# A change to a kernel

A Trainium2 kernel in raw Bass. Each change is traced through the code before it is run; then its result is given, and at the end why.

## The inputs

From the reference program:

~~~python
kernel_name = 'mk_gps_d1_gnn_r32_8f5331'
~~~

The reference program's inputs, by name, type and shape:

~~~text
x: float32 [3125, 256]
src: int32 [53125]
dst: int32 [53125]
L0_gnn_W_qkv: float32 [256, 768]
L0_gnn_b_qkv: float32 [768]
L0_gnn_W_out: float32 [512, 256]
L0_gnn_b_out: float32 [256]
L0_mix_Wq: float32 [256, 256]
L0_mix_bq: float32 [256]
L0_mix_Wk: float32 [256, 256]
L0_mix_bk: float32 [256]
L0_mix_Wv: float32 [256, 256]
L0_mix_bv: float32 [256]
L0_mix_Wfc: float32 [256, 256]
L0_mix_bfc: float32 [256]
L0_ffn_gate_w: float32 [256, 8]
L0_ffn_gate_b: float32 [8]
L0_ffn_w1: float32 [8, 256, 1024]
L0_ffn_b1: float32 [8, 1024]
L0_ffn_w2: float32 [8, 1024, 256]
L0_ffn_b2: float32 [8, 256]
~~~

## The kernel

This version passes the check below. Parts that the changes do not touch are left out, as marked.

~~~python
from contextlib import ExitStack
import concourse.bass as bass
from concourse import mybir
F32 = mybir.dt.float32
F32R = mybir.dt.float32r
BF16 = mybir.dt.bfloat16
I32 = mybir.dt.int32
ALU = mybir.AluOpType
ACT = mybir.ActivationFunctionType
AX = mybir.AxisListType
P = 128
LN_EPS = 1e-5
# ... lines 13 to 15 left out
U = 20
KRING = U // 2
HOTS = U // 2
# ... lines 19 to 25 left out
        self.N, self.D = x.shape
# ... lines 27 to 31 left out
        self.KD = self.D // P
# ... lines 33 to 35 left out
        self.NP = self.NB + self.NB % 2
# ... lines 37 to 50 left out
    def __init__(self, eng, sem, start=0):
        self.eng, self.sem, self.n = eng, sem, start
# ... lines 53 to 58 left out
def gps_layer(nc, x, src, dst, W_qkv, b_qkv, W_out, b_out, Wq, bq, Wk, bk, Wv, bv, Wfc, bfc,
# ... lines 60 to 62 left out
    with top:
# ... lines 64 to 68 left out
        t = {
            "ident": keep("ident", [P, P]),
            "ident16": keep("ident16", [P, P], BF16),
# ... lines 72 to 79 left out
        t["x1"] = keep("x1", [P, z.NP + 1, z.D])
        t["stats2"] = keep("stats2", [P, z.NP, 6])
        with ExitStack() as first:
# ... lines 83 to 97 left out
            t["gram"] = sb("gram", [P, z.KD, z.D + 1])
            with ExitStack() as qs:
# ... lines 100 to 105 stand in the diff
                score_stage(nc, z, t, k_tab, v_tab, x_buf)
            sb, _, sem = allocators(nc, first)
# ... lines 108 to 115 left out
def project_stage(nc, z, t, x, src, dst, W_qkv, b_qkv, W_out, b_out, Wq, bq, Wk, bk, Wv, bv, Wfc, bfc,
                  k_tab):
    N, D, H, KD, NB, NP, NT, E = z.N, z.D, z.H, z.KD, z.NB, z.NP, z.NT, z.E
# ... lines 119 to 124 left out
    XT = ceil_div(NB - 1, XPARTS)
    with ExitStack() as st:
# ... lines 127 to 143 stand in the diff
        pack_rows = sb("pack_rows", [P, z.TG, P])
        dstT = sb("dstT", [P, TW])
# ... lines 146 to 162 left out
        inside = sb("inside", [P, z.SPAD])
        wk = sb("wk", [P, KD, D])
# ... lines 165 to 173 stand in the diff
        cleared, eyes, consts, selectors = sem("cleared"), sem("eyes"), sem("consts"), sem("selectors")
# ... lines 175 to 188 stand in the diff
                pool.memset(src_rows[:, :, :], 0).then_inc(cleared, 1)
                pool.memset(dst_rows[:, :, :], (1 << PACK_BITS) - 1).then_inc(cleared, 1)
                pool.memset(count[:, :], 0.0).then_inc(cleared, 1)
                for eye in (t["ident"], t["ident16"]):
                    pool.memset(eye[:, :], 0.0).then_inc(eyes, 1)
                pool.wait_ge(eyes, 2)
                for eye in (t["ident"], t["ident16"]):
# ... lines 196 to 199 left out
                pool.memset(xn[:, :, D:D + 2], 1.0).then_inc(consts, 1)
                pool.memset(t["ones"][:, :], 1.0).then_inc(consts, 1)
                pool.memset(zrow[:, :], 0.0).then_inc(consts, 1)
# ... lines 203 to 227 left out
                pool.tensor_scalar(var_eps[:, :], mv[:, :, 1], LN_EPS, None, ALU.add).then_inc(rooted, 1)
                pool.memset(minus_half[:, :], -0.5).then_inc(rooted, 1)
                pool.wait_ge(rooted, 2)
                pool.tensor_tensor(rstd[:, :], var_eps[:, :], minus_half[:, :], ALU.pow).then_inc(ln, 1)
                pool.sem_inc(q_split, 4)
                with pool.Fori(0, NP // 2) as i:
                    for j in range(2):
                        part = [t["q3"][:, bass.ds(i * (2 * 3 * D) + (3 * j + m) * D, D)] for m in range(3)]
                        pool.wait_ge(q_out, i * 4 + (2 * j + 2))
                        pool.sem_inc(passed, 1)
                        pool.tensor_tensor(q_rest[:, j, :], qf[:, j, :], part[0], ALU.subtract).then_inc(q_split, 1)
# ... lines 239 to 241 left out
                        pool.sem_inc(passed, 1)
                        pool.tensor_tensor(part[2], q_rest[:, j, :], part[1], ALU.subtract).then_inc(q_split, 1)
            @block.sync
            def _(sp):
# ... lines 246 to 260 left out
                with sp.Fori(0, NP // 2) as i:
                    for j in range(2):
# ... lines 263 to 266 left out
                        sp.sem_inc(k_free, 1)
            @block.scalar
            def _(act):
# ... lines 270 to 278 left out
                def copy_turned(tile, slot):
                    act.wait_ge(turned, tile + 1)
                    act.activation(xnT_now[:, slot, :, :], ps_T[:, slot, 0:KD * P].rearrange("p (k c) -> p k c", k=KD),
                                   ACT.Copy).then_inc(xnT_ready, 1)
                    act.activation(t["xnT"][:, :, bass.ds(tile * P, P)],
                                   ps_T[:, slot, 0:KD * P].rearrange("p (k c) -> p k c", k=KD),
                                   ACT.Copy).then_inc(xnT_ready, 1)
                act.sem_inc(xnT_ready, 1)
                for n, w_t in enumerate((t["wkT"], t["wvT"], t["wfcT"])):
                    act.wait_ge(w_turned, n + 1)
                    act.activation(w_t[:, :, :].rearrange("p k n -> p (k n)"), ps_qkv[:, 1, 1, :], ACT.Copy)\
                        .then_inc(w_copied, 1)
                act.wait_ge(consts, 2)
                for k in range(KD):
                    act.activation(t["bq_wide"][:, k, :], t["ones"][:, :], ACT.Copy, scale=bq_col[:, k:k + 1])\
                        .then_inc(w_copied, 1)
                copy_turned(0, 0)
                with act.Fori(0, NP // 2) as i:
                    for j in range(2):
                        tile = i * 2 + j
                        act.wait_ge(qkv_done, tile + 1)
                        copy_turned(tile + 1, (j + 1) % 2)
            @block.vector
            def _(dve):
                def normalise(tile, slot):
                    dve.tensor_scalar(xn[:, slot, 0:D], xt[:, bass.ds(tile, 1), :], mv[:, bass.ds(tile, 1), 0],
                                      rstd[:, bass.ds(tile, 1)], ALU.subtract, ALU.mult).then_inc(xn_ready, 1)
# ... lines 306 to 308 left out
                dve.scalar_tensor_tensor(out=pack_rows[:, :, :], in0=src_rows[:, :, :], scalar=float(1 << PACK_BITS),
                                         in1=dst_rows[:, :, :], op0=ALU.mult, op1=ALU.add).then_inc(tab_rows, 1)
# ... lines 311 to 322 left out
                for i in range(NP + 1):
                    dve.bn_aggr(mv[:, i, :], stats[:, i, :]).then_inc(ln, 1)
# ... lines 325 to 331 left out
                c.add(dve.tensor_tensor(pack_diff[:, LEFT:LEFT + TW - 1], packT[:, 0:TW - 1], packT[:, 1:TW],
                                        ALU.subtract))
# ... lines 334 to 349 left out
                c.add(dve.tensor_tensor(first_diag[:, :], first_step[:, :], t["ident"][:, 0:NP], ALU.mult))
# ... lines 351 to 357 left out
                dve.sem_inc(k_free, 2)
                dve.sem_inc(qkv_free, 3)
                base = c.n
                dve.wait_ge(w_in, 32)
# ... lines 362 to 368 stand in the diff
                                                 in1=pack_diff[:, bass.ds(LEFT - 1 - tile, z.SPAD)],
                                                 op0=ALU.is_ge, op1=ALU.mult).then_inc(tab, 1)
                        dve.wait_ge(tab, i * 4 + (base + 2 * j + 1))
                        dve.tensor_tensor(pack_step[:, :], pack_step[:, :], moved[:, :], ALU.add).then_inc(tab, 1)
                        dve.wait_ge(qkv_done, tile + 2)
                        dve.wait_ge(q_split, i * 6 + (3 * j + 1))
                        dve.wait_ge(k_free, tile + 1)
                        q16 = t["q3"][:, bass.ds(i * (2 * 3 * D) + 3 * j * D, D)]
                        for part, o, signal in ((0, qf[:, j, :], q_out), (0, q16, q_out),
                                                (1, k_out_sb[:, j, :], k_out)):
                            cols = slice(part * z.DH, (part + 1) * z.DH)
# ... lines 380 to 385 left out
                        dve.sem_inc(qkv_free, 1)
# ... lines 387 to 396 left out
                c.add(dve.scalar_tensor_tensor(out=t["dst_rel"][:, :], in0=win_f[:, :], scalar=-float(P),
                                               in1=dst_f[:, :], op0=ALU.mult, op1=ALU.add))
# ... lines 399 to 401 left out
                c.add(dve.scalar_tensor_tensor(out=inside[:, :], in0=t["dst_rel"][:, :], scalar=float(P),
                                               in1=inside[:, :], op0=ALU.is_lt, op1=ALU.mult))
                c.settle()
                c.add(dve.scalar_tensor_tensor(out=moved[:, :], in0=dst_f[:, :], scalar=1.0,
# ... lines 406 to 413 stand in the diff
                    pe.wait_ge(xn_ready, tile + 1)
                    for k in range(KD):
                        last = pe.transpose(ps_T[:, slot, k * P:(k + 1) * P], xn[:, slot, k * P:(k + 1) * P],
# ... lines 417 to 423 stand in the diff
                    for g in range(z.TG):
                        last = pe.transpose(ps_qkv[:, 0, r, g * P:(g + 1) * P], edge_rows[:, g, :], t["ident"][:, :])
                last.then_inc(tab_turned, 1)
                pe.wait_ge(mix_in, 16 * 11)
                for n, w_sb in enumerate((wk, wv, wfc)):
                    if n:
                        pe.wait_ge(w_copied, n)
# ... lines 431 to 434 left out
                    last.then_inc(w_turned, 1)
                pe.wait_ge(consts, 7 + P // z.DH)
                pe.wait_ge(tab, 3 + NB - 1)
                pe.matmul(ps_qkv[:, 1, 0, 0:NP], t["ones"][:, :], count[:, :], start=True, stop=True)\
                    .then_inc(tab_counted, 1)
# ... lines 440 to 458 stand in the diff
                            for k in range(KD):
                                qk_cols = wqkv[:, k, a * W3:(a + 1) * W3].rearrange(
                                    "p (h c) -> p h c", c=3 * z.DH)[:, :, 0:2 * z.DH]
                                last = pe.matmul(ps_qkv[:, j, a, 0:W2].rearrange("p (h c) -> p h c", c=2 * z.DH),
# ... lines 463 to 472 stand in the diff
    loops = ((0, NP // 2, True), (NP // 2, STEPS // U - NP // 2, False))
    assert NP // 2 < STEPS // U
    with ExitStack() as st:
        sb, ps, sem = allocators(nc, st)
        k_in = sb("k_in", [P, KRING, D])
        index = sb("index", [P, U], I32)
        hot = sb("hot", [P, HOTS, P], BF16)
        hotT = sb("hotT", [P, 4, P], BF16)
        prod = sb("prod", [P, 4, D])
# ... lines 482 to 488 stand in the diff
        staged, hot_ready, hot_turned, hotT_ready = (sem("staged"), sem("hot_ready"), sem("hot_turned"),
                                                     sem("hotT_ready"))
# ... lines 491 to 496 stand in the diff
            @block.sync
            def _(sp):
# ... lines 499 to 503 left out
                sp.sem_inc(v_free, 1)
                with sp.Fori(0, NP) as i:
                    sp.wait_ge(v_ready, i + 2)
                    sp.dma_start(v_tab[bass.ds(i * P, P), :], v_out[:, :]).then_inc(v_sent, 16)
                    sp.wait_ge(v_sent, i * 16 + 16)
                    sp.sem_inc(v_free, 1)
            @block.gpsimd
            def _(pool):
                pool.memset(zeros[:, :], 0.0).then_inc(zeroed, 1)
                with pool.Fori(0, STEPS // U) as i:
                    for j in range(U):
# ... lines 515 to 518 left out
                        pool.sem_inc(passed, 1)
                        pool.indirect_dma_start(k_in[:, r, :], None, k_tab,
                                                bass.IndirectOffsetOnAxis(ap=index[:, j:j + 1], axis=0))\
                            .then_inc(k_landed[r // 2], 16)
            @block.scalar
            def _(act):
                for first, count, with_v in loops:
                    at = first * U
                    with act.Fori(0, count) as i:
                        for j in range(U):
                            if with_v and j % HALF == 0:
                                tile = i * 2 + j // HALF
                                act.wait_ge(v_done, i * 2 + (j // HALF + 1))
                                act.activation(xT_v[:, :, :], t["xnT"][:, :, bass.ds(tile * P, P)],
                                               ACT.Copy).then_inc(x_copied, 1)
# ... lines 534 to 539 stand in the diff
                    dve.tensor_scalar(hot[:, slot, :], t["lane"][:, :], t["dst_rel"][:, bass.ds(s, 1)], None,
                                      ALU.is_equal).then_inc(hot_ready, 1)
                def stage_indices(column, s):
                    dve.tensor_copy(index[:, column:column + HALF], t["src_step"][:, bass.ds(s, HALF)])\
                        .then_inc(staged, 1)
                stage_indices(0, 0)
                stage_indices(HALF, HALF)
                dve.sem_inc(dot_done, KRING)
                dve.sem_inc(score_done, 4)
                dve.sem_inc(v_ready, 1)
# ... lines 550 to 552 left out
                for first, count, with_v in loops:
                    at = first * U
                    with dve.Fori(0, count) as i:
                        for j in range(0, U, 2):
                            r, a = j % KRING, j % 4
                            dve.wait_ge(q_ready, i * U + (at + j + 2))
                            dve.wait_ge(k_landed[r // 2], i * 64 + (64 * first + 32 * (j // KRING + 1)))
                            dve.wait_ge(score_done, i * U + (at + j + 2))
                            dve.tensor_tensor(prod[:, a:a + 2, :], k_in[:, r:r + 2, :], ps_q[:, a:a + 2, :],
                                              ALU.mult).then_inc(dot_done, 2)
                            for m in range(2):
                                one_hot(i * U + (at + j + m + AHEAD), (j + m + AHEAD) % HOTS)
                            dve.wait_ge(dot_done, i * U + (at + j + 2 + KRING))
                            dve.tensor_reduce(t["scores"][:, bass.ds(i * U + (at + j), 2), :],
                                              prod[:, a:a + 2, :].rearrange("p a (h c) -> p a h c", h=H),
# ... lines 568 to 573 stand in the diff
                                dve.wait_ge(v_free, i * 2 + (m + 1))
                                dve.tensor_tensor(v_out[:, :].rearrange("p (h c) -> p h c", h=H),
                                                  ps_v[:, 0:D].rearrange("p (h c) -> p h c", h=H),
                                                  t["bqkv"][:, :].rearrange("p (h c) -> p h c", h=H)[:, :, 2 * z.DH:],
                                                  ALU.add).then_inc(v_ready, 1)
            @block.tensor
            def _(pe):
                def turn(s, j):
# ... lines 582 to 587 stand in the diff
                    at = first * U
                    with pe.Fori(0, count) as i:
                        node_tile = load_windows(pe, t["window"], i, z.NB - 1, at)
                        for j in range(U):
                            turn(i * U + (at + j + 2), (j + 2) % U)
                            pe.wait_ge(hotT_ready, i * U + (at + j + 1))
                            pe.wait_ge(dot_done, i * U + (at + j + 1 + KRING - 4))
                            for m in range(3):
                                last = pe.matmul(ps_q[:, j % 4, :], hotT[:, j % 4, :],
                                                 t["q3"][:, bass.ds(node_tile[j] * (3 * D) + m * D, D)],
                                                 start=(m == 0), stop=(m == 2))
                            last.then_inc(q_ready, 1)
                            if with_v and j % HALF == 3:
                                m = j // HALF
                                pe.wait_ge(x_copied, i * 2 + (m + 1))
                                pe.wait_ge(v_ready, i * 2 + (m + 1))
                                for k in range(KD):
                                    v_cols = t["wqkv"][:, k, :].rearrange("p (h c) -> p h c", h=H)[:, :, 2 * z.DH:]
# ... lines 606 to 611 stand in the diff
    return [eng.snap(r, min_val=0, max_val=highest) for r in regs]
def softmax_stage(nc, z, t, v_tab):
    H, CJ, SPAD, D, KD, N = z.H, z.CJ, z.SPAD, z.D, z.KD, z.N
# ... lines 615 to 619 left out
    with ExitStack() as st:
        sb, ps, sem = allocators(nc, st)
# ... lines 622 to 624 left out
        S = sb("S", [P, L])
# ... lines 626 to 648 left out
        gram, rows = t["gram"], t["mix_rows"]
        ps_in = ps("ps_in", [P, 4, 512])
        ps_small = ps("ps_small", [P, 2, 512])
        ps_mix = ps("ps_mix", [P, KD, 512])
# ... lines 653 to 658 left out
        with nc.Block() as block:
# ... lines 660 to 740 left out
            def _(act):
                for n in range(2 * NG):
                    act.wait_ge(turned_in, n + 1)
                    g = n % NG
                    act.activation((keyT if n < NG else S)[:, g * GJ * P:(g + 1) * GJ * P], ps_in[:, n % 4, :],
                                   ACT.Copy, scale=1.0 if n < NG else COEF).then_inc(copied_in, 1)
                act.wait_ge(v, 3)
                act.activation(pen[:, :], starts[:, :], ACT.Copy, scale=-BIG).then_inc(act_done, 1)
                act.wait_ge(mix_pe, 1)
                act.activation(s_row[:, :], ps_mix[0:1, 0, 0:D], ACT.Copy).then_inc(mix_act, 1)
                act.activation(k_sum[:, :], ps_mix[0:1, 1, 0:D], ACT.Copy).then_inc(mix_act, 1)
                act.wait_ge(mix_pe, 2)
                act.activation(gk[:, :, :], ps_mix[:, :, 0:D], ACT.Copy).then_inc(mix_act, 1)
                act.wait_ge(mix_pe, 3)
                for k in range(KD):
                    act.activation(vk[:, k, :], ps_mix[:, k, k * P:(k + 1) * P], ACT.Copy).then_inc(mix_act, 1)
                for step, o in ((4, rfc), (5, t["mix_rhs"])):
                    act.wait_ge(mix_pe, step)
                    act.activation(o[:, :, :], ps_mix[:, :, 0:D], ACT.Copy).then_inc(mix_act, 1)
                act.wait_ge(mix_pe, 6)
                act.activation(t["out_bias"][:, :], ps_mix[:, 0, 0:D], ACT.Copy).then_inc(mix_act, 1)
# ... lines 762 to 766 left out
            def _(dve):
# ... lines 768 to 795 left out
                dve.sem_inc(swept, 1)
# ... lines 797 to 818 left out
                dve.sem_inc(swept, 1)
# ... lines 820 to 834 left out
                for g in range(NG):
                    cols = slice(g * GJ * P, (g + 1) * GJ * P)
                    dve.tensor_tensor(S[:, cols], S[:, cols], fwd[:, cols], ALU.subtract).then_inc(shifted, 1)
# ... lines 838 to 847 left out
def message_stage(nc, z, t, v_tab):
    D, H = z.D, z.H
    W = D + H
    HALF = U // 2
    ZSPLIT = z.NP // 2
    with ExitStack() as st:
        sb, ps, sem = allocators(nc, st)
        v_in, index, v_landed = t["v_in"], t["index_v"], t["v_landed"]
        hot = sb("hot_v", [P, 4, P])
# ... lines 857 to 859 left out
        staged, hot_ready, v_used, exp_ready = sem("staged_v"), sem("hot_v_ready"), sem("v_used"), sem("exp_ready")
# ... lines 861 to 863 left out
        with nc.Block() as block:
            @block.gpsimd
            def _(pool):
                pool.memset(t["acc"][:, ZSPLIT:, :], 0.0).then_inc(acc_zero_pool, 1)
                with pool.Fori(0, z.STEPS // U - 1) as i:
                    for j in range(U):
                        if j % HALF == 0:
                            pool.wait_ge(v_used, i * U + (j + HALF))
                            pool.wait_ge(staged, i * 2 + (j // HALF + 1))
                            pool.sem_inc(passed, 1)
# ... lines 874 to 879 left out
            def _(act):
# ... lines 881 to 883 left out
                def distances(s, slot):
                    for m in range(2):
                        act.activation(far[:, slot + m, :], t["lane"][:, :], ACT.Abs, scale=-1.0,
                                       bias=t["dst_rel"][:, bass.ds(s + m, 1)]).then_inc(far_ready, 1)
# ... lines 888 to 903 left out
            def _(dve):
                def weight(s, r, slot):
                    dve.tensor_tensor(weighted[:, slot:slot + 2, 0:D].rearrange("p a (h c) -> p a h c", h=H),
                                      v_in[:, r:r + 2, :].rearrange("p a (h c) -> p a h c", h=H),
                                      t["scores"][:, bass.ds(s, 2), :].unsqueeze(3)
                                      .to_broadcast([P, 2, H, z.DH]), ALU.mult).then_inc(v_used, 2)
                dve.sem_inc(added, 4)
# ... lines 911 to 915 left out
                with dve.Fori(0, z.STEPS // U) as i:
                    node_tile = load_windows(dve, t["window"], i, z.NB - 1)
                    for j in range(0, U, 2):
# ... lines 919 to 921 left out
                        if j % HALF == HALF - 2:
                            a = j + 2 - HALF
                            dve.tensor_copy(index[:, a:a + HALF],
                                            t["src_step"][:, bass.ds(i * U + (U + a), HALF)]).then_inc(staged, 1)
# ... lines 926 to 932 left out
            def _(pe):
                pe.sem_inc(summed, 1)
# ... lines 935 to 943 left out
def sublayer_stage(nc, z, t):
    D, H, KD, NB, NP, NT, N = z.D, z.H, z.KD, z.NB, z.NP, z.NT, z.N
    with ExitStack() as st:
        sb, ps, sem = allocators(nc, st)
# ... lines 948 to 957 left out
        msg_ready, turned, copied, out_done, evac = (sem("msg_ready"), sem("turned2"), sem("copied2"),
                                                     sem("out_done"), sem("evac2"))
        with nc.Block() as block:
            @block.scalar
            def _(act):
                def copy_turned(tile, slot):
                    act.wait_ge(turned, tile + 1)
                    act.activation(msgT[:, slot, :, :], ps_T[:, slot, 0:KD * P].rearrange("p (k c) -> p k c", k=KD),
                                   ACT.Copy).then_inc(copied, 1)
                    act.activation(xT_now[:, slot, :, :], t["xnT"][:, :, bass.ds(tile * P, P)],
                                   ACT.Copy).then_inc(copied, 1)
# ... lines 969 to 972 left out
            def _(dve):
# ... lines 974 to 976 left out
                def finish(i, j):
# ... lines 978 to 981 left out
                    rows = t["x1"][:, bass.ds(tile, 1), :]
                    dve.tensor_tensor(rows, rows, part[:, j, :].unsqueeze(1), ALU.add).then_inc(evac, 1)
                    dve.wait_ge(evac, i * 4 + (2 * j + 6))
                    dve.sem_inc(passed, 1)
                    dve.bn_stats(t["stats2"][:, bass.ds(tile, 1), :], rows).then_inc(ln2, 1)
                dve.sem_inc(evac, 4)
                with dve.Fori(0, NP // 2) as i:
# ... lines 989 to 991 left out
            def _(pool):
                def message(tile, slot):
                    pool.tensor_tensor(msg[:, slot, :].rearrange("p (h c) -> p h c", h=H),
                                       t["acc"][:, bass.ds(tile, 1), 0:D].rearrange("p a (h c) -> p (a h) c", h=H),
                                       rden[:, bass.ds(tile, 1), :].rearrange("p a h -> p (a h)").unsqueeze(2)
                                       .to_broadcast([P, H, z.DH]), ALU.mult).then_inc(msg_ready, 1)
# ... lines 998 to 1000 left out
                with pool.Fori(0, NP // 2 - 1) as i:
                    for j in range(2):
                        tile = i * 2 + j
                        pool.wait_ge(turned, tile + 1)
                        pool.sem_inc(passed_msg, 1)
                        message(tile + 2, j)
            @block.tensor
            def _(pe):
                def turn(tile, slot):
# ... lines 1010 to 1013 left out
                    last.then_inc(turned, 1)
# ... lines 1015 to 1028 left out
                with pe.Fori(0, NP // 2 - 1) as i:
                    for j in range(2):
                        tile_sum(i, j, True)
                for j in range(2):
                    tile_sum(NP // 2 - 1, j, j == 0)
# ... lines 1034 to 1039 stand in the diff
    FAR = 1 << 20
    with ExitStack() as st:
        sb, ps, sem = allocators(nc, st)
        h = sb("h", [P, NP, D])
        hT = sb("hT", [P, 2, 2 * KD, P])
        mv = sb("mv2", [P, NP, 2])
        rstd = sb("rstd2", [P, NP])
        var_eps = sb("var_eps2", [P, NP])
        minus_half = sb("minus_half2", [P, NP])
# ... lines 1049 to 1099 left out
        ready, small_in, ln2, rooted = sem("ready"), sem("small_in"), sem("ln2_aggr"), sem("rooted2")
        h_ready, turned, hT_ready, logit_done, logit_out = (
            sem("h_ready"), sem("turned3"), sem("hT_ready"), sem("logit_done"), sem("logit_out"))
# ... lines 1103 to 1116 left out
        with nc.Block() as block:
            @block.sync
            def _(sp):
                def load_w1(e):
                    sp.dma_start(w1_raw[:, :, :],
                                 w1[bass.ds(e, 1), :, :].rearrange("a (k p) f -> p (a k) f", p=P)).then_inc(w1_in, 16)
                def load_w2(e):
                    sp.dma_start(w2_raw[:, :, :],
                                 w2[bass.ds(e, 1), :, :].rearrange("a (k p) d -> p (a k) d", p=P)).then_inc(w2_in, 16)
                def load_b2(e, slot):
                    sp.dma_start(b2_wide[:, slot, :],
                                 b2[bass.ds(e, 1), :].rearrange("a d -> (a d)").partition_broadcast(P))\
                        .then_inc(b2_in[slot], 16)
                def load_rows(e, slot):
                    sp.dma_start(xb[:, slot, :, :],
                                 x_buf[bass.ds(e * CAP_ROWS, CAP_ROWS), :].rearrange("(c p) d -> p c d", p=P))\
                        .then_inc(xb_in[slot], 16)
                def store_rows(e, slot):
                    sp.dma_start(y_buf[bass.ds(e * CAP_ROWS, CAP_ROWS), :].rearrange("(c p) d -> p c d", p=P),
# ... lines 1136 to 1149 left out
                with sp.Fori(0, X // 2 - 1) as i:
                    for j in range(2):
# ... lines 1152 to 1161 left out
                        sp.sem_inc(y_free, 1)
# ... lines 1163 to 1167 left out
                for g, (a, b) in enumerate(groups):
                    b = min(b, NB - 1)
                    sp.wait_ge(x2_ready, g + 1)
                    if b > a:
                        sp.dma_start(out[a * P:b * P, :].rearrange("(n p) d -> p n d", p=P), t["x1"][:, a:b, :])\
                            .then_inc(out_sent, 16)
                sp.dma_start(out[(NB - 1) * P:N, :], t["x1"][0:NT, NB - 1, :]).then_inc(out_sent, 16)
                sp.wait_ge(out_sent, 16 * (ceil_div(NB - 1, YT) + 1))
            @block.gpsimd
            def _(pool):
                pool.memset(minus_half[:, :], -0.5).then_inc(rooted, 1)
# ... lines 1179 to 1185 stand in the diff
                pool.memset(hid[:, :, CAP:CAP_ROWS], 0.0).then_inc(ready, 1)
                pool.iota(lane_less[:, :], [[1, X]], base=-X, channel_multiplier=0,
# ... lines 1188 to 1194 left out
                pool.tensor_tensor(w1_lo[:, :, :], w1_raw[:, :, :], w1_hi[:, :, :], ALU.subtract).then_inc(w1_split, 1)
                pool.wait_ge(route_done, 1)
                for n in range(NB):
                    pool.indirect_dma_start(x_buf, bass.IndirectOffsetOnAxis(ap=to_row[:, n:n + 1], axis=0),
                                            h[:, n, :], None, bounds_check=X * CAP_ROWS - 1,
                                            oob_is_err=False).then_inc(scattered, 16)
                def low_w2(highs):
                    pool.wait_ge(w2_hi_ready, highs)
                    pool.tensor_tensor(w2_lo[:, :, :], w2_raw[:, :, :], w2_hi[:, :, :], ALU.subtract)\
                        .then_inc(w2_split, 1)
                with pool.Fori(0, X - 1) as i:
                    low_w2(i * 2 + 2)
                    pool.wait_ge(w1_hi_ready, i * 2 + 4)
                    pool.tensor_tensor(w1_lo[:, :, :], w1_raw[:, :, :], w1_hi[:, :, :], ALU.subtract)\
# ... lines 1209 to 1213 left out
                for n in range(NB):
                    pool.indirect_dma_start(h[:, n, :], None, y_buf,
                                            bass.IndirectOffsetOnAxis(ap=from_row[:, n:n + 1], axis=0))\
                        .then_inc(y_back[n // YT], 16)
            @block.scalar
            def _(act):
                def high_w1(half):
                    act.activation(w1_hi[:, half, :], w1_raw[:, half, :], ACT.Copy).then_inc(w1_hi_ready, 1)
                def high_w2(half):
                    chunks = slice(half * FT // 2, (half + 1) * FT // 2)
                    act.activation(w2_hi[:, chunks, :], w2_raw[:, chunks, :], ACT.Copy).then_inc(w2_hi_ready, 1)
                act.wait_ge(b1_turned, 1)
                act.activation(b1T[:, :], ps_y[:, 0, 0:X * FT], ACT.Copy).then_inc(b1_ready, 1)
                for pair in range(NP // 2):
                    act.wait_ge(turned, pair + 1)
                    act.activation(hT[:, pair % 2, :, :], ps_T[:, pair % 2, :].rearrange("p (k c) -> p k c", c=P),
                                   ACT.Copy).then_inc(hT_ready, 1)
# ... lines 1231 to 1235 left out
                def copy_rows(turns):
                    act.wait_ge(xb_turned, turns)
                    for k in range(KD):
                        act.activation(xbT_hi[:, k, :], ps_T[:, k, :], ACT.Copy).then_inc(xbT_hi_ready, 1)
                def hidden(i, j, more):
                    for f in range(FT):
# ... lines 1242 to 1244 left out
                        act.activation(hid[:, f % 2, 0:CAP], ps_h[:, f % 2, 0:CAP], ACT.Relu,
                                       bias=b1T[:, bass.ds(i * (2 * FT) + (j * FT + f), 1)]).then_inc(hid_ready, 1)
# ... lines 1247 to 1257 left out
                with act.Fori(0, X // 2 - 1) as i:
# ... lines 1259 to 1262 left out
                for g, (a, b) in enumerate(groups):
                    act.wait_ge(y_back[g], 16 * (b - a))
                    for n in range(a, b):
                        act.activation(h[:, n, :], h[:, n, :], ACT.Copy, scale=weight[:, n:n + 1]).then_inc(y_scaled, 1)
            @block.vector
            def _(dve):
                dve.sem_inc(y_ready, 1)
                for n in range(NP):
                    dve.bn_aggr(mv[:, n, :], t["stats2"][:, n, :]).then_inc(ln2, 1)
# ... lines 1272 to 1280 stand in the diff
                    .then_inc(logit_out, 1)
                dve.wait_ge(logit_out, 1)
# ... lines 1283 to 1290 left out
                dve.tensor_tensor(logits[:, :, :], logits[:, :, :], wide(top[:, :]), ALU.subtract).then_inc(exps, 1)
# ... lines 1292 to 1296 left out
                run(dve.tensor_tensor(is_top[:, :, :], is_top[:, :, :],
                                      lane_less[:, :].unsqueeze(1).to_broadcast([P, NP, X]), ALU.mult))
# ... lines 1299 to 1308 left out
                run(dve.tensor_tensor(running[:, :, :], running[:, :, :], tile_total[:, :, :], ALU.subtract))
                run(dve.tensor_tensor(rank[:, :, :], running[:, :, :],
                                      ps_s[:, 0, 0:NP * X].rearrange("p (t e) -> p t e", e=X), ALU.add))
                run(dve.tensor_tensor(rank[:, :, :], rank[:, :, :], chosen[:, :, :], ALU.mult))
                run(dve.tensor_reduce(pos[:, :], rank[:, :, :], AX.X, ALU.add))
                run(dve.tensor_scalar(kept[:, :], pos[:, :], float(CAP), None, ALU.is_le))
                run(dve.tensor_tensor(weight[:, :], prob[:, :], kept[:, :], ALU.mult))
                run(dve.tensor_scalar(dropped[:, :], dropped[:, :], 0.0, None, ALU.is_ge))
                run(dve.tensor_tensor(dropped[:, :], dropped[:, :], kept[:, :], ALU.is_ge))
                run(dve.tensor_scalar(first_row[:, :], choice[:, :], float(X), float(CAP_ROWS), ALU.add, ALU.mult))
                run(dve.tensor_scalar(pos_c[:, :], pos[:, :], float(CAP), -1.0, ALU.min, ALU.add))
                run(dve.tensor_tensor(row_f[:, 0, :], first_row[:, :], pos_c[:, :], ALU.add))
                run(dve.scalar_tensor_tensor(out=row_f[:, 1, :], in0=dropped[:, :], scalar=float(FAR),
                                             in1=row_f[:, 0, :], op0=ALU.mult, op1=ALU.add))
                run(dve.tensor_copy(from_row[:, :], row_f[:, 0, :]))
                run(dve.tensor_copy(to_row[:, :], row_f[:, 1, :]))
                dve.sem_inc(route_done, 1)
                dve.sem_inc(y_free, 2)
                def split_rows(done):
                    for k in range(KD):
                        dve.wait_ge(xbT_hi_ready, done + k + 1)
                        dve.tensor_tensor(xbT_lo[:, k, :], ps_T[:, k, :], xbT_hi[:, k, :], ALU.subtract)\
                            .then_inc(xbT_lo_ready, 1)
                def expert(i, j, more):
                    for f in range(FT):
# ... lines 1334 to 1337 left out
                        dve.tensor_tensor(hid_lo[:, f, :], hid[:, f % 2, :], hid_hi[:, f, :],
                                          ALU.subtract).then_inc(hid_split, 1)
# ... lines 1340 to 1354 left out
                for g, (a, b) in enumerate(groups):
# ... lines 1356 to 1366 left out
                    dve.tensor_tensor(t["x1"][:, a:b, :], t["x1"][:, a:b, :], pos_part, ALU.add).then_inc(x2_ready, 1)
                    dve.wait_ge(x2_ready, g + 1)
            @block.tensor
            def _(pe):
                pe.wait_ge(small_in, 48)
                pe.transpose(ps_y[:, 0, 0:X * FT], b1_rows[:, :], t["ident"][0:X * FT, 0:X * FT]).then_inc(b1_turned, 1)
                def turn(pair):
                    for m in range(2):
                        pe.wait_ge(h_ready, pair * 2 + m + 1)
# ... lines 1376 to 1378 left out
                    last.then_inc(turned, 1)
# ... lines 1380 to 1429 left out
                pe.sem_inc(y_done, 1)
# ... lines 1431 to 1454 left out
~~~

## The check

Each version is built for the chip and then run in the instruction-level simulator with its race detector on. The run must end, and the outputs must be finite and agree with the reference within bounds. A version can fail by a data race, a semaphore race, a deadlock, NaN or inf, wrong values, a read of memory that it has not written, or a refusal by the build. The simulator fills memory that was never written with NaN and refuses most reads of bytes that still belong to an earlier tile.

## Change 1, to the kernel above

~~~diff
--- before.py
+++ after.py
@@ -100,6 +100,10 @@
                 sb, _, _ = allocators(nc, qs)
                 t["wqkv"] = sb("wqkv", [P, z.KD, 3 * z.D])
                 t["bqkv"] = sb("bqkv", [P, 3 * z.D])
+                t["xn"] = sb("xn", [P, 2, z.D + 2])
+                t["mv"] = sb("mv", [P, z.NP + 1, 2])
+                t["rstd"] = sb("rstd", [P, z.NP + 1])
+                t["zrow"] = sb("zrow", [1, 512])
                 t["q3"] = sb("q3", [P, z.NP * 3 * z.D], BF16)
                 project_stage(nc, z, t, x, src, dst, W_qkv, b_qkv, W_out, b_out, Wq, bq, Wk, bk, Wv, bv,
                               Wfc, bfc, k_tab)
@@ -127,17 +131,14 @@
         sb, ps, sem = allocators(nc, st)
         xt = t["x1"]
         stats = sb("stats", [P, NP + 1, 6])
-        mv = sb("mv", [P, NP + 1, 2])
-        rstd = sb("rstd", [P, NP + 1])
         var_eps = sb("var_eps", [P, NP + 1])
         minus_half = sb("minus_half", [P, NP + 1])
-        xn = sb("xn", [P, 2, D + 2])
+        xn, mv, rstd, zrow = t["xn"], t["mv"], t["rstd"], t["zrow"]
         xnT_now = sb("xnT_now", [P, 2, KD, P])
         wqkv, bqkv = t["wqkv"], t["bqkv"]
         qf = sb("qf", [P, 2, D])
         q_rest = sb("q_rest", [P, 2, D])
         k_out_sb = sb("k_out_sb", [P, 2, D])
-        zrow = sb("zrow", [1, 512])
         dst_rows = sb("dst_rows", [P, z.TG, P], I32)
         src_rows = sb("src_rows", [P, z.TG, P], I32)
         dst_rows_f = sb("dst_rows_f", [P, z.TG, P])
@@ -165,9 +166,7 @@
         wv = sb("wv", [P, KD, D])
         wfc = sb("wfc", [P, KD, D])
         bq_col = sb("bq_col", [P, KD])
-        gram = t["gram"]
         ps_T = ps("ps_T", [P, 2, 512])
-        ps_G = ps("ps_G", [P, KD, 512])
         ps_qkv = ps("ps_qkv", [P, 2, 2, 512])
         rooted = sem("rooted")
         passed = sem("passed")
@@ -175,14 +174,14 @@
         x_in = [sem(f"x_in{part}") for part in range(XPARTS + 1)]
         w_in, mix_in, edges_in = sem("w_in"), sem("mix_in"), sem("edges_in")
         ln, xn_ready, turned, xnT_ready = sem("ln"), sem("xn_ready"), sem("turned"), sem("xnT_ready")
-        gram_done, qkv_done, qkv_free = sem("gram_done"), sem("qkv_done"), sem("qkv_free")
+        qkv_done, qkv_free = sem("qkv_done"), sem("qkv_free")
         q_out, k_out = sem("q_out"), sem("k_out")
         q_split = sem("q_split")
         k_sent = [sem("k_sent0"), sem("k_sent1")]
         k_free = sem("k_free")
         tab, tab_rows, tab_turned, tab_counted = sem("tab"), sem("tab_rows"), sem("tab_turned"), sem("tab_counted")
         tab_started = sem("tab_started")
-        w_turned, w_copied, gram_out = sem("w_turned"), sem("w_copied"), sem("gram_out")
+        w_turned, w_copied = sem("w_turned"), sem("w_copied")
         with nc.Block() as block:
             @block.gpsimd
             def _(pool):
@@ -362,7 +361,7 @@
                 with dve.Fori(0, NP // 2) as i:
                     for j in range(2):
                         tile = i * 2 + j
-                        dve.wait_ge(gram_done, tile + 1)
+                        dve.wait_ge(turned, tile + 1)
                         normalise(tile + 1, (j + 1) % 2)
                         dve.scalar_tensor_tensor(out=moved[:, :], in0=step_no[:, :],
                                                  scalar=first_step[:, bass.ds(tile, 1)],
@@ -406,8 +405,6 @@
                                                in1=inside[:, :], op0=ALU.add, op1=ALU.mult))
                 c.settle()
                 c.add(dve.tensor_scalar(t["key"][:, :], moved[:, :], -1.0, None, ALU.add))
-                dve.wait_ge(gram_done, NP + 2)
-                dve.tensor_copy(gram[:, :, :], ps_G[:, :, 0:D + 1]).then_inc(gram_out, 1)
             @block.tensor
             def _(pe):
                 def turn(tile, slot):
@@ -417,7 +414,6 @@
                                             t["ident"][:, :])
                     last.then_inc(turned, 1)
                 pe.sem_inc(qkv_done, 1)
-                pe.sem_inc(gram_done, 1)
                 pe.wait_ge(eyes, 4)
                 pe.wait_ge(tab_rows, 1)
                 for r, edge_rows in enumerate((dst_rows_f, pack_rows)):
@@ -440,19 +436,12 @@
                 pe.wait_ge(tab_started, 1)
                 pe.matmul(ps_qkv[:, 1, 0, 0:z.SPAD], t["ones"][0:NP, :], started[0:NP, :], start=True, stop=True)\
                     .then_inc(tab_counted, 1)
-                for k in range(KD):
-                    pe.matmul(ps_G[:, k, 0:D + 2], zrow[:, 0:P], zrow[:, 0:D + 2], start=True, stop=False,
-                              skip_group_check=True)
                 turn(0, 0)
                 pe.wait_ge(w_copied, 3)
                 pe.wait_ge(w_in, 32)
                 with pe.Fori(0, NP // 2) as i:
                     for j in range(2):
                         tile = i * 2 + j
-                        for k in range(KD):
-                            last = pe.matmul(ps_G[:, k, 0:D + 2], xn[:, j, k * P:(k + 1) * P], xn[:, j, :],
-                                             start=False, stop=False, skip_group_check=True)
-                        last.then_inc(gram_done, 1)
                         pe.wait_ge(xnT_ready, tile * 2 + 2)
                         pe.wait_ge(qkv_free, tile + 2)
                         for a in range(2):
@@ -463,10 +452,6 @@
                                                  xnT_now[:, j, k, :], qk_cols, start=(k == 0), stop=(k == KD - 1))
                         last.then_inc(qkv_done, 1)
                         turn(tile + 1, (j + 1) % 2)
-                for k in range(KD):
-                    last = pe.matmul(ps_G[:, k, 0:D + 2], zrow[:, 0:P], zrow[:, 0:D + 2], start=False, stop=True,
-                                     skip_group_check=True)
-                last.then_inc(gram_done, 1)
 def score_stage(nc, z, t, k_tab, v_tab, x_buf):
     D, H, KD, NP, STEPS = z.D, z.H, z.KD, z.NP, z.STEPS
     HALF = U // 2
@@ -482,7 +467,9 @@
         zeros = sb("zeros", [P, CAP_ROWS // P * D])
         xT_v = sb("xT_v", [P, KD, P])
         v_out = sb("v_out", [P, D])
-        ps_hot = ps("ps_hot", [P, 4, 1024], BF16)
+        ps_hot = ps("ps_hot", [P, 4, 512], BF16)
+        ps_G = ps("ps_G", [P, KD, 512])
+        xn = t["xn"]
         ps_q = ps("ps_q", [P, 4, D])
         ps_v = ps("ps_v", [P, 512])
         k_landed = [sem(f"k_landed{r}") for r in range(KRING // 2)]
@@ -491,6 +478,7 @@
         passed = sem("passed_k")
         q_ready, dot_done, score_done = sem("q_ready"), sem("dot_done"), sem("score_done")
         zeroed, padded, tail_zero = sem("zeroed"), sem("padded"), sem("tail_zero")
+        xn_ready, gram_done, gram_out = sem("xn_ready_v"), sem("gram_done"), sem("gram_out")
         x_copied, v_done, v_ready, v_sent, v_free = (sem("x_copied"), sem("v_done"), sem("v_ready"), sem("v_sent"),
                                                      sem("v_free"))
         with nc.Block() as block:
@@ -534,6 +522,9 @@
                             act.wait_ge(hot_turned, i * U + (at + j + 1))
                             act.activation(hotT[:, j % 4, :], ps_hot[:, j % 4, 0:P], ACT.Copy)\
                                 .then_inc(hotT_ready, 1)
+                    if with_v:
+                        act.wait_ge(gram_done, NP + 3)
+                        act.activation(t["gram"][:, :, :], ps_G[:, :, 0:D + 1], ACT.Copy).then_inc(gram_out, 1)
             @block.vector
             def _(dve):
                 def one_hot(s, slot):
@@ -568,6 +559,13 @@
                                               AX.X, ALU.add).then_inc(score_done, 2)
                             if j % HALF == HALF - 2:
                                 stage_indices(j + 2 - HALF, i * U + (at + U + j + 2 - HALF))
+                            if with_v and j % HALF == 0:
+                                m = j // HALF
+                                dve.wait_ge(gram_done, i * 2 + (m + 1))
+                                tile = i * 2 + m
+                                dve.tensor_scalar(xn[:, m, 0:D], t["x1"][:, bass.ds(tile, 1), :],
+                                                  t["mv"][:, bass.ds(tile, 1), 0], t["rstd"][:, bass.ds(tile, 1)],
+                                                  ALU.subtract, ALU.mult).then_inc(xn_ready, 1)
                             if with_v and j % HALF == HALF // 4 * 4:
                                 m = j // HALF
                                 dve.wait_ge(v_done, i * 2 + (m + 2))
@@ -582,6 +580,10 @@
                     pe.wait_ge(hot_ready, s + 1)
                     pe.transpose(ps_hot[:, j % 4, 0:P], hot[:, j % HOTS, :], t["ident16"][:, :]).then_inc(hot_turned, 1)
                 pe.sem_inc(v_done, 1)
+                pe.sem_inc(gram_done, 2)
+                for k in range(KD):
+                    pe.matmul(ps_G[:, k, 0:D + 2], t["zrow"][:, 0:P], t["zrow"][:, 0:D + 2], start=True, stop=False,
+                              skip_group_check=True)
                 turn(0, 0)
                 turn(1, 1)
                 for first, count, with_v in loops:
@@ -606,6 +608,18 @@
                                     last = pe.matmul(ps_v[:, 0:D].rearrange("p (h c) -> p h c", h=H), xT_v[:, k, :],
                                                      v_cols, start=(k == 0), stop=(k == KD - 1))
                                 last.then_inc(v_done, 1)
+                            if with_v and j % HALF == 7:
+                                m = j // HALF
+                                pe.wait_ge(xn_ready, i * 2 + (m + 1))
+                                for k in range(KD):
+                                    last = pe.matmul(ps_G[:, k, 0:D + 2], xn[:, m, k * P:(k + 1) * P], xn[:, m, :],
+                                                     start=False, stop=False, skip_group_check=True)
+                                last.then_inc(gram_done, 1)
+                    if with_v:
+                        for k in range(KD):
+                            last = pe.matmul(ps_G[:, k, 0:D + 2], t["zrow"][:, 0:P], t["zrow"][:, 0:D + 2],
+                                             start=False, stop=True, skip_group_check=True)
+                        last.then_inc(gram_done, 1)
 def load_windows(eng, window, i, highest, at=0):
     regs = [eng.alloc_register(f"window_{at}_{j}") for j in range(U)]
     eng.load(regs, window[0:1, bass.ds(i * U + at, U)])
@@ -1034,6 +1048,7 @@
 def expert_stage(nc, z, t, gate_w, gate_b, w1, b1, w2, b2, x_buf, y_buf, out):
     N, D, KD, NB, NP, NT, X, F, FT, CAP = z.N, z.D, z.KD, z.NB, z.NP, z.NT, z.X, z.F, z.FT, z.CAP
     CT = CAP_ROWS // P
+    FIRST = 4
     YT = 4
     groups = [(a, min(a + YT, NB)) for a in range(0, NB, YT)]
     CAPE = CAP + CAP % 2
@@ -1179,7 +1194,9 @@
                 pool.wait_ge(ln2, NP)
                 pool.tensor_scalar(var_eps[:, :], mv[:, :, 1], LN_EPS, None, ALU.add).then_inc(rooted, 1)
                 pool.wait_ge(rooted, 2)
-                pool.tensor_tensor(rstd[:, :], var_eps[:, :], minus_half[:, :], ALU.pow).then_inc(rooted, 1)
+                for tiles in (slice(0, FIRST), slice(FIRST, NP)):
+                    pool.tensor_tensor(rstd[:, tiles], var_eps[:, tiles], minus_half[:, tiles], ALU.pow)\
+                        .then_inc(rooted, 1)
                 pool.memset(upper16[:, :], 1.0).then_inc(ready, 1)
                 pool.memset(ones16[:, :], 1.0).then_inc(ready, 1)
                 pool.memset(zeros[:, :], 0.0).then_inc(ready, 1)
@@ -1272,9 +1289,11 @@
                 dve.wait_ge(ln2, NP)
                 dve.wait_ge(rooted, 3)
                 dve.wait_ge(small_in, 48)
-                with dve.Fori(0, NP) as i:
-                    dve.tensor_scalar(h[:, bass.ds(i, 1), :], t["x1"][:, bass.ds(i, 1), :], mv[:, bass.ds(i, 1), 0],
-                                      rstd[:, bass.ds(i, 1)], ALU.subtract, ALU.mult).then_inc(h_ready, 1)
+                for n in range(NP):
+                    if n == FIRST:
+                        dve.wait_ge(rooted, 4)
+                    dve.tensor_scalar(h[:, n, :], t["x1"][:, n, :], mv[:, n, 0:1], rstd[:, n:n + 1],
+                                      ALU.subtract, ALU.mult).then_inc(h_ready, 1)
                 dve.wait_ge(logit_done, 1)
                 dve.tensor_tensor(logits[:, :, :], ps_s[:, 0, 0:NP * X].rearrange("p (t e) -> p t e", e=X),
                                   gate_bias[:, :].unsqueeze(1).to_broadcast([P, NP, X]), ALU.add)\
~~~

### Trace

1. Hunks in order.
- 100: `xn`, `mv`, `rstd`, `zrow` are allocated in `qs`, so they live through `score_stage`.
- 127, 165, 175: `project_stage` takes them from `t`; `ps_G`, `gram_done`, `gram_out` leave it.
- 362: the DVE wait before `normalise` goes from `gram_done >= tile+1` to `turned >= tile+1`.
- 406 to 463: the gram copy, `sem_inc(gram_done, 1)` and the opening, loop and closing gram matmuls are removed.
- 482: `ps_hot` goes from 1024 to 512 bf16 per slot; `ps_G` [P, KD, 512] is added.
- 491: new semaphores `xn_ready_v`, `gram_done`, `gram_out`.
- 534: ACT copies `ps_G` to `t["gram"]` after the first loop.
- 568: DVE recomputes `xn[:, m, 0:D]` at j = 0 and 10.
- 582, 606: PE seeds `gram_done` with 2, opens the group, accumulates at j = 7 and 17, closes.
- 1034, 1179, 1272: `rstd2` is computed in two pieces split at `FIRST = 4`; the `h` loop is unrolled.

2. Shapes. `w1_hi[:, half, :]` is indexed by two halves and `w_t` "p (k n)" is copied from a 512-wide row, which gives KD = 2, D = 256. U = 20, HALF = 10.

3. PSUM total in `score_stage`. Before: `ps_hot` 4 × 2 KiB = 4 banks, `ps_q` 4 × 256 × 4 B = 2 banks, `ps_v` 1 bank, total 7. After: `ps_hot` 4 × 512 × 2 B = 4 KiB = 2 banks, `ps_G` 2 banks, `ps_q` 2, `ps_v` 1. The total is 7 of 8, so it fits. `ps_G[:, k, 0:258]` starts on a bank boundary and stays within 512 columns.

4. `xn` slot reuse in `project_stage`. `normalise(tile+1, (j+1)%2)` overwrites the slot of tile−1. The only reader left is `turn(tile-1)`. `turn(n)` raises `turned` to n+1, so `turned >= tile+1` means `turn(tile)` is complete, and the increment sits on its last transpose. Tile 0: wait 1, met by `turn(0, 0)`. Tile 1: wait 2, met by `turn(1, 1)`, which needs `xn_ready >= 2` from the previous DVE trip. Last tile NP−1: wait NP, and PE raises `turned` to NP+1. No cycle arises, and the wait is stricter than the slot needs.

5. Waits removed with the blocks. `dve.wait_ge(gram_done, NP + 2)` guarded only the removed copy. The old opening matmuls read `zrow` after `pe.wait_ge(consts, ...)`; the new ones read it one block later, as the moved loop matmuls do the ones columns from `pool.memset(xn[:, :, D:D + 2], 1.0)`. Both writes remain, and DVE rewrites only `0:D`. `mv` and `rstd` are written in full in the first block. `t["x1"]` is next changed in `sublayer_stage`.

6. `gram_done` and `xn_ready` in `score_stage`. Start value 2. DVE tile t waits `gram_done >= t+1`. Overwriting slot t%2 needs gram(t−2) complete, which is value 2 + (t−1) = t+1. Tiles 0 and 1 wait 1 and 2, met by the seed. Tile 2 waits 3, which is gram(0). Tile NP−1 waits NP. PE tile t waits `xn_ready >= t+1`, raised only by DVE in order. After NP tiles the value is NP+2, the closing matmuls make NP+3, and ACT waits for `NP + 3`. The counts agree.

7. Cycle test. Trip 0: DVE at j = 0 needs `q_ready >= 2` (PE j = 1), then writes tile 0; PE takes it at j = 7. DVE at j = 10 needs `q_ready >= 12`, and PE passes j = 7 with tile 0 only. PE j = 17 needs tile 1, written at DVE j = 10. Trip 1, DVE j = 0 needs gram(0), long done. ACT at the loop end waits for the close, which follows PE's last j = 19. That iteration calls `turn` for steps at+20 and at+21, needing `hot_ready` from DVE and whatever line 581 onward waits for. It needs `hotT_ready` only up to step 19 in the printed wait. No deadlock is shown.

8. Accumulation bits of `ps_G`. The `start=True` matmuls write zeros over 128 partitions of each of the two banks. Nothing else writes those banks, so no other `start=True` clears them. ACT reads them only after the close.

9. The bank map of `ps_hot`. A slot is now 1024 B: slots 0 and 1 lie in one bank, slots 2 and 3 in the next. Before, each slot had 2048 B, a bank to itself, though only `0:P` is used. Question: can PE write one slot while ACT reads its bank mate?
- Writer: `pe.transpose(ps_hot[:, j % 4, 0:P], ...)` after `pe.wait_ge(hot_ready, s + 1)`, raising `hot_turned`.
- Reader: `act.wait_ge(hot_turned, i * U + (at + j + 1))`, then `act.activation(hotT[:, j % 4, :], ps_hot[:, j % 4, 0:P], ...)`.
- Step 0: `turn(0, 0)` completes and `hot_turned` = 1. ACT may then read slot 0. With v at j = 0 it first waits `v_done >= 1`, met by the seed, and copies `xT_v`. PE runs `turn(1, 1)` into slot 1, same bank, all 128 partitions. Its wait is `hot_ready >= 2` from DVE, with no ACT semaphore before it.
- Middle: at j = 1 PE issues `turn(3)` into slot 3 having waited only `hotT_ready >= 1` (copy of step 0). ACT may be reading slot 2 once `hot_turned` = 3. At j = 3, `turn(5)` writes slot 1 after `hotT_ready >= 3`, while the copy of step 4 reads slot 0.
- Last trip: j = 17 writes step 19 into slot 3 with `hotT_ready >= at+17` known, while step 18's copy from slot 2 is free to run.
The printed `turn` holds no wait on `hotT_ready`. The Trainium skill, "PSUM — Partial Sum Buffer", states that two engines on one bank and quadrant at once collide even on disjoint columns, and that guards must go by bank, not address. The conflict is unordered on every second step.

10. Expert stage. `rooted`: memset 1, `var_eps` 2, first piece 3, second 4. DVE waits 3 before n = 0..3 and 4 at n = 4. The two Pool pieces write disjoint columns and both follow `pool.wait_ge(rooted, 2)`. Each carries its own increment, issued in order. `mv[:, n, 0:1]` and `rstd[:, n:n+1]` are [P, 1] fp32 scalars in SBUF. `h_ready` still counts to NP. Any later use of `rooted` is in lines left out.

11. SBUF. About 4 KiB of small tiles live longer, beside the tiles of `score_stage`; the total cannot be formed from the printed lines.

12. Weighing. Counts, slots and space of the moved gram computation agree, and the expert split is ordered. The fault is step 9: halving `ps_hot` puts a PE transpose and an ACT copy in one bank with nothing ordering them, starting with `turn(1, 1)` against the copy of step 0. `project_stage` runs before it and shows no fault. The forecast is a PSUM bank conflict reported as a data race early in `score_stage`.

Verdict before the run: it fails with a data race (chance of passing: 22 in 100).

### Result

The version failed with a data race.

~~~text
PsumBankConflict: PSUM bank conflict (core 0): Activation READ(ps_hot) and the earlier PE WRITE(ps_hot) both use PSUM bank 0, partitions 0-31, and nothing orders them: the earlier instruction is PE instruction #184 and engine Activation is only synchronized with PE instructions through #183.
Prior Instruction I-1782 :  PE Matmult wait:S[hot_ready]>=2 out=[dt.bfloat16@ps_hot_set+512:[[2048, 128], [1, 128]]] in=[dt.bfloat16@ident16_set:[[128, 128], [1, 128]], dt.bfloat16@hot_set+128:[[1280, 128], [1, 128]]] start_tensor_calc=True stop_tensor_calc=True is_transpose=True tile_size=(128, 128) tile_position=(0, 0)  update:S[hot_turned]++1
Current Instruction I-941 : ACT Activation wait:S[hot_turned]>=R[Activation_tmp_938] out=[dt.bfloat16@hotT_set:[[512, 128], [1, 128]]] in=[dt.bfloat16@ps_hot_set:[[2048, 128], [1, 128]], 0, 1, 0] func=ActivationFunctionType.Copy  update:S[hotT_ready]++1
~~~

## Trying a fix

Step 9 names it: PE #184 is `turn(1, 1)`, writing `ps_hot_set+512`; Activation reads slot 0 in bank 0, synchronized through #183. A repair needs one bank per slot within two banks, and step s's copy ordered before the transpose of s + 2.

~~~diff
--- before.py
+++ after.py
@@ -468,5 +468,5 @@
         xT_v = sb("xT_v", [P, KD, P])
         v_out = sb("v_out", [P, D])
-        ps_hot = ps("ps_hot", [P, 4, 512], BF16)
+        ps_hot = ps("ps_hot", [P, 2, 1024], BF16)
         ps_G = ps("ps_G", [P, KD, 512])
         xn = t["xn"]
@@ -521,5 +521,5 @@
                                                ACT.Copy).then_inc(x_copied, 1)
                             act.wait_ge(hot_turned, i * U + (at + j + 1))
-                            act.activation(hotT[:, j % 4, :], ps_hot[:, j % 4, 0:P], ACT.Copy)\
+                            act.activation(hotT[:, j % 4, :], ps_hot[:, j % 2, 0:P], ACT.Copy)\
                                 .then_inc(hotT_ready, 1)
                     if with_v:
@@ -579,5 +579,5 @@
                 def turn(s, j):
                     pe.wait_ge(hot_ready, s + 1)
-                    pe.transpose(ps_hot[:, j % 4, 0:P], hot[:, j % HOTS, :], t["ident16"][:, :]).then_inc(hot_turned, 1)
+                    pe.transpose(ps_hot[:, j % 2, 0:P], hot[:, j % HOTS, :], t["ident16"][:, :]).then_inc(hot_turned, 1)
                 pe.sem_inc(v_done, 1)
                 pe.sem_inc(gram_done, 2)
@@ -592,6 +592,6 @@
                         node_tile = load_windows(pe, t["window"], i, z.NB - 1, at)
                         for j in range(U):
+                            pe.wait_ge(hotT_ready, i * U + (at + j + 1))
                             turn(i * U + (at + j + 2), (j + 2) % U)
-                            pe.wait_ge(hotT_ready, i * U + (at + j + 1))
                             pe.wait_ge(dot_done, i * U + (at + j + 1 + KRING - 4))
                             for m in range(3):
~~~

Each slot fills one 2 KiB bank, and PSUM stays at 7 banks. `turn(s + 2)` reuses the bank of step s only after `hotT_ready >= s + 1`. U is even, so parity holds across trips. The copy of step s needs only `turn(s)`, issued two steps earlier, so the earlier wait closes no cycle. The remaining risk is a second fault in the moved gram work or the expert split, whose counts agree in steps 6 and 10. Chance of passing: 88 in 100.

The patched version passed the check.

The run confirms that the patch cures the fault in the build and simulator; the patched version was not run on a chip. It gives up an overlap: `turn(s + 2)` may no longer run beside the copy of step s, which sat in another bank. The moved gram work and the expert split passed with it, but no run tested either hunk alone. The try's "A repair needs" is too strong. The bank rule would also be met with four slots in two banks if each odd step's transpose waited for the copy of the step before, though the transposes issued past a loop's end would then need care to avoid a deadlock, and one of the eight banks is still free. The try's "needs only `turn(s)`" leaves out waits that precede some copies in ACT's order: `v_done` before steps 0 and 10 of each trip of the first loop, and `gram_done >= NP + 3` before the second loop. PE raises each of those counts before it reaches the moved wait for the copy concerned, so no cycle closes.

## Why change 1 failed

The rule comes from the Trainium skill, "PSUM — Partial Sum Buffer": two engines on one bank and quadrant at once collide, even on disjoint columns. Before the change `[P, 4, 1024]` bf16 gave each slot a 2 KiB bank of its own, which protected the same unordered lines. On a chip an overlap raises `PSUM_COLLISION` and can give the reader wrong data (not run).

The trace in hindsight. The forecast was right, and step 9 decided it. Its later cases (j = 1, 3, 17) recount correctly. A slip stands in step 4: the `xn_ready >= 2` that `turn(1, 1)` needs comes from DVE's tile 0 (i = 0, j = 0), in the same `Fori` trip as tile 1 and not the previous one. Another stands in step 7: j = 19 calls `turn` once, for step `i * U + at + 21`, and the turn of step `i * U + at + 20` belongs to j = 18. Neither affects the finding that there is no cycle.

Step 2 inferred KD = 2, D = 256 from usage. Steps 7, 10 and 11 rested partly on left-out lines. The patched version changes only `ps_hot`, its slot index and the place of one wait. Its pass agrees, for the build and simulator, with what the trace says of the space, the `gram_done` counts, the cycle test and the `rooted` split, without testing each alone. The trace named no second fault.

To carry over. When a PSUM ring is shrunk to free banks, compute the bytes per slot: if two slots fall in one 2 KiB bank, check that accesses to them by different engines in the same quadrant are ordered, whichever goes first.
